# A change to a kernel

A Trainium2 kernel in Tile. Each change is traced through the code before it is run; then its result is given, and at the end why.

## The inputs

From the reference program:

~~~python
kernel_name = 'mk_conv_seq_d1_conv_nhwc128_f3ea0d'
~~~

The reference program's inputs, by name, type and shape:

~~~text
x: float32 [2, 256, 128, 128]
L0_conv_ln_t_w: float32 [128]
L0_conv_ln_t_b: float32 [128]
L0_conv_t_wi: float32 [384, 128]
L0_conv_t_bi: float32 [384]
L0_conv_t_wo: float32 [128, 128]
L0_conv_t_bo: float32 [128]
L0_conv_ln_f_w: float32 [128]
L0_conv_ln_f_b: float32 [128]
L0_conv_f_wi: float32 [384, 128]
L0_conv_f_bi: float32 [384]
L0_conv_f_wo: float32 [128, 128]
L0_conv_f_bo: float32 [128]
L0_conv_ln_n_w: float32 [128]
L0_conv_ln_n_b: float32 [128]
L0_conv_w1: float32 [512, 128]
L0_conv_b1: float32 [512]
L0_conv_w2: float32 [128, 512]
L0_conv_b2: float32 [128]
~~~

## The kernel

This version passes the check below. Parts that the changes do not touch are left out, as marked.

~~~python
import math
from contextlib import ExitStack
from functools import partial
import concourse.bass as bass
import concourse.tile as tile
from concourse import mybir
from concourse.masks import make_identity
from concourse._compat import with_exitstack
F32 = mybir.dt.float32
BF16 = mybir.dt.bfloat16
I32 = mybir.dt.int32
AF = mybir.ActivationFunctionType
ALU = mybir.AluOpType
AX = mybir.AxisListType
PSUM = bass.MemoryType.PSUM
DRAM = bass.MemoryType.DRAM
P = 128
H = 4
# ... lines 19 to 22 left out
NT = 4
GA = 8
GB = 16
RUN = 32
# ... lines 27 to 35 left out
def load_constants(ctx, tc, x, t_wiT, t_woT, f_wiT, f_woT, w1T, w2T, cols, rows):
    nc = tc.nc
    B, T, FB, C = x.shape
    k = Consts()
    k.NI = w1T.shape[1] // P
# ... lines 41 to 67 left out
    k.wiT.append(weight(f_wiT, 3 * C, "f_wiT_sb"))
    k.woT.append(weight(f_woT, C, "f_woT_sb"))
# ... lines 70 to 81 left out
def shifted_path(tc, k, x, out):
    nc = tc.nc
    B, T, FB, C = x.shape
    NI = k.NI
    NC_T = T // P
    scale = 1.0 / math.sqrt(D)
    with ExitStack() as ctx:
        gconst = ctx.enter_context(tc.tile_pool(name="gconst", bufs=1))
        xpool = ctx.enter_context(tc.tile_pool(name="gx", bufs=3))
        work = ctx.enter_context(tc.tile_pool(name="gwork", bufs=3))
        small = ctx.enter_context(tc.tile_pool(name="gsmall", bufs=6))
        ps_s = ctx.enter_context(tc.tile_pool(name="gps_s", bufs=2, space=PSUM))
        ps = ctx.enter_context(tc.tile_pool(name="gps", bufs=4, space=PSUM))
# ... lines 95 to 111 left out
        for i in (2, 7):
            t = gconst.tile([P, 1], F32, name=f"bqs{i}")
            nc.vector.tensor_scalar_mul(t, k.cols[:, i : i + 1], scale)
            bqs.append(t)
        def col(i):
            return k.cols[:, i : i + 1]
        def norm_transposed(src, w_col, b_col):
# ... lines 119 to 127 left out
            xp = ps.tile([P, NT * P], F32, name="xp", tag="ps")
# ... lines 129 to 136 left out
        def attention(src, dst, which, banks, mask, exp_after):
# ... lines 138 to 140 left out
            qp = ps.tile([P, NT * P], F32, name="qp", tag="ps")
            nc.tensor.matmul(qp, wi[:, 0:C], xnT, start=True, stop=True)
            qT = work.tile([P, NT * P], F32, name="qT")
            nc.scalar.activation(qT, qp, AF.Identity, bias=bqs[which], scale=scale)
            kp = ps.tile([P, NT * P], F32, name="kp", tag="ps")
            nc.tensor.matmul(kp, wi[:, C : 2 * C], xnT, start=True, stop=True)
            kT = work.tile([P, NT * P], F32, name="kT")
            nc.scalar.activation(kT, kp, AF.Identity, bias=col(c0 + 3), scale=1.0)
            vp = ps.tile([P, NT, C], F32, name="vp", tag="ps")
            for i in range(NT):
                nc.tensor.matmul(
                    vp[:, i], xnT[:, i * P : (i + 1) * P], wi[:, 2 * C : 3 * C], start=True, stop=True
                )
            v = work.tile([P, NT, C], F32, name="v")
            nc.vector.tensor_copy(v, vp)
            pT = {}
            for bi, (rows_, _) in enumerate(banks):
                nb = sum(len(ks) for _, _, ks in rows_)
                nr = len(rows_)
                for hp in range(H // 2):
                    sp = ps_s.tile([P, 2, 512], F32, name="sp")
                    for j in range(2):
                        nc.tensor.matmul(
                            sp[:, j, 0 : nb * P], ident_b, mask.rearrange("p a b -> p (a b)"),
                            start=True, stop=False,
                        )
                    for ri, (qi, n, ks) in enumerate(rows_):
                        for j in range(2):
                            r = slice((2 * hp + j) * D, (2 * hp + j + 1) * D)
                            nc.tensor.matmul(
                                sp[:, j, n * P : (n + len(ks)) * P],
# ... lines 172 to 176 left out
                    if nr == nb:
                        nc.vector.tensor_reduce(
                            nmax, sp[:, :, 0 : nb * P].rearrange("p j (n k) -> p j n k", k=P),
                            AX.X, ALU.max, negate=True,
                        )
                    else:
                        for ri, (_, n, ks) in enumerate(rows_):
                            nc.vector.tensor_reduce(
                                nmax[:, :, ri : ri + 1], sp[:, :, n * P : (n + len(ks)) * P],
# ... lines 186 to 189 left out
                    for j in range(2):
                        for ri, (_, n, ks) in enumerate(rows_):
                            e = nc.scalar.activation(
                                p[:, j, n * P : (n + len(ks)) * P],
                                sp[:, j, n * P : (n + len(ks)) * P],
# ... lines 195 to 214 left out
                    for j in range(2):
                        tp = ps.tile([P, 512], F32, name="tp", tag="ps")
                        for n in range(nb):
                            nc.tensor.transpose(
                                tp[:, n * P : (n + 1) * P], p[:, j, n * P : (n + 1) * P], k.ident
                            )
                        t = work.tile([P, nb * P], F32, name="pT", tag="pT", bufs=6)
                        if j == 0:
                            nc.vector.tensor_copy(t, tp[:, 0 : nb * P])
                        else:
                            nc.scalar.copy(t, tp[:, 0 : nb * P])
                        pT[bi, 2 * hp + j] = t
            op = ps.tile([P, NT * P], F32, name="op", tag="ps")
            for bi, (_, cols_) in enumerate(banks):
                for c, (ki, n, m, qi) in enumerate(cols_):
                    first = c == 0 or qi >= cols_[c - 1][3] + cols_[c - 1][2]
                    last = c == len(cols_) - 1 or cols_[c + 1][3] >= qi + m
                    for h in range(H):
# ... lines 233 to 239 left out
            yp = ps.tile([P, NT, C], F32, name="yp", tag="ps")
            for i in range(NT):
                nc.tensor.matmul(yp[:, i], oT[:, i * P : (i + 1) * P], wo, start=True, stop=True)
            nc.vector.tensor_tensor(dst, yp, dst, ALU.add)
        last_exp = [None]
        last_gelu = [None]
        def order_act(ins, after):
            if after is not None:
# ... lines 248 to 254 left out
        for s in range(seq_per):
            a = s * NC_T
            banks_t.append(([(a, 0, [a]), (a + 1, 1, [a, a + 1])], [(a, 0, 2, a), (a + 1, 2, 1, a + 1)]))
# ... lines 258 to 276 left out
        banks_f = [([(i, i, [i]) for i in range(NT)], [(i, i, 1, i) for i in range(NT)])]
        for b in range(B):
            x1v = k.x1[b].rearrange("t f c -> f t c")
            outv = out[b].rearrange("t f c -> f t c")
            for t0 in range(0, T, GB):
                xt = xpool.tile([P, GB, C], F32, name="xb", tag="x")
                nc.sync.dma_start(xt, x1v[:, t0 : t0 + GB, :])
                x2 = xpool.tile([P, GB, C], F32, name="x2", tag="x2", bufs=2)
                nc.gpsimd.tensor_tensor(
                    x2, xt, k.rows[:, 1:2, :].to_broadcast([P, GB, C]), ALU.add
                )
                after = last_gelu[0]
                for g in range(0, GB, NT):
                    attention(
                        lambda i: xt[:, g + i, :], x2[:, g : g + NT, :], 1, banks_f, mask_f, after
                    )
                after = last_exp[0]
                for g in range(0, GB, NT):
                    cur = x2[:, g : g + NT, :]
                    xnT = norm_transposed(lambda i: cur[:, i, :], 10, 11)
                    hT = work.tile([P, NI, NT * P], F32, name="hT", bufs=2)
                    for j in range(NI):
                        hp_ = ps.tile([P, NT * P], F32, name="hp", tag="ps")
                        nc.tensor.matmul(hp_, k.w1T[:, j * P : (j + 1) * P], xnT, start=True, stop=True)
                        e = nc.scalar.activation(hT[:, j, :], hp_, AF.Gelu, bias=col(12 + j), scale=1.0)
                        order_act(e, after)
                        last_gelu[0] = e.ins
                    res = work.tile([P, NT, C], F32, name="res")
                    nc.gpsimd.tensor_tensor(
                        res, cur, k.rows[:, 2:3, :].to_broadcast([P, NT, C]), ALU.add
                    )
                    zp = ps.tile([P, NT, C], F32, name="zp", tag="ps")
                    for i in range(NT):
                        for j in range(NI):
                            nc.tensor.matmul(
                                zp[:, i], hT[:, j, i * P : (i + 1) * P], k.w2T[:, j, :],
                                start=(j == 0), stop=(j == NI - 1),
                            )
                    nc.vector.tensor_tensor(res, zp, res, ALU.add)
                    nc.sync.dma_start(outv[:, t0 + g : t0 + g + NT, :], res)
def by_rows(t):
    return t.rearrange("p (t i q) -> p i t q", i=NT, q=D)
def by_tile(t):
    return t.rearrange("p (i t q) -> p i t q", i=NT, q=D)
class Group:
    four = None
# ... lines 323 to 328 stand in the diff
    def bias(self):
        pass
    def statistics(self):
        path, vector = self.path, self.path.vector
        self.mv = self.means()
        stats = path.small.tile([P, NT, 6], F32, name="stats")
        for i in range(NT):
            vector.bn_stats(stats[:, i, :], self.src()[:, i, :])
        for i in range(NT):
            vector.bn_aggr(self.mv[:, i, :], stats[:, i, :])
    def means(self):
        if self.four is None:
            return self.path.small.tile([P, NT, 2], F32, name="mv", bufs=16)
        if self is self.four.groups[0]:
            mvs = self.path.small.tile([P, NT * NT, 2], F32, name="mvs", bufs=3)
            self.four.mv = mvs[:, 0 : NT * len(self.four.groups)]
        return self.four.part(self.four.mv, self)
    def root(self):
        path, gpsimd = self.path, self.path.gpsimd
        self.rstd = path.small.tile([P, NT], F32, name="rstd", bufs=16)
        gpsimd.tensor_scalar(self.rstd, self.mv[:, :, 1], EPS, None, ALU.add)
        gpsimd.tensor_tensor(self.rstd, self.rstd, path.k.mhalf, ALU.pow)
    def root_by_scalar(self, to=None):
        path, n = self.path, self.mv.shape[1]
        ln = path.small.tile([P, n], F32, name=f"lnv{n}")
        path.scalar.activation(ln, self.mv[:, :, 1], AF.Ln, bias=path.eps)
        self.root0 = path.small.tile([P, n], F32, name="root0") if to is None else to
        path.scalar.activation(self.root0, ln, AF.Exp, scale=-0.5)
    def root_in_spare(self):
        path = self.path
        self.root_by_scalar(path.ps[path.banks["b2"]][:, BANK - self.mv.shape[1] :])
    def root_in_bank(self):
        path = self.path
        self.root_by_scalar(path.ps[path.banks["b2"]][:, 0 : self.mv.shape[1]])
    def refine(self):
        path, vector, y, n = self.path, self.path.vector, self.root0, self.mv.shape[1]
        t = path.small.tile([P, n], F32, name=f"vy{n}")
        vector.scalar_tensor_tensor(t, self.mv[:, :, 1], EPS, y, ALU.add, ALU.mult)
        vector.scalar_tensor_tensor(t, t, -0.5, y, ALU.mult, ALU.mult)
        if n == NT:
            self.rstd = path.small.tile([P, NT], F32, name="rstd", bufs=16)
        else:
            self.rstd = path.small.tile([P, NT * NT], F32, name="rstds", bufs=3)[:, 0:n]
        vector.scalar_tensor_tensor(self.rstd, t, 1.5, y, ALU.add, ALU.mult)
    def normalize(self):
        path, vector = self.path, self.path.vector
# ... lines 375 to 377 left out
        self.xh = xh.rearrange("p (t c w) -> p c t w", t=NT, w=row)[:, 0:H, :, 0:D]
# ... lines 379 to 385 left out
    def turn(self):
        path = self.path
        z = path.work.tile([P, H, P], F32, name="z", bufs=2)
# ... lines 389 to 391 left out
        self.turned = path.dram.tile([H, D, NT, P], F32, name="turned")
# ... lines 393 to 395 left out
        path = self.path
# ... lines 397 to 399 left out
        path = self.path
# ... lines 401 to 405 left out
    def turn_by_tensor(self, bank, engine):
        path = self.path
        self.turned = path.bank([P, NT, NT, D], "turn", bank)
# ... lines 409 to 413 left out
        to = self.xnT.rearrange("p (i t q) -> p t i q", i=NT, q=D)
        (engine.copy if engine is path.scalar else engine.tensor_copy)(to, self.turned)
# ... lines 416 to 421 left out
    def second_half(self):
        pass
    def second_function(self):
        pass
    def second_mask(self):
        pass
    def queries_keys(self):
        pass
    def take_query(self):
        pass
    def take_key(self):
        pass
    def values(self):
        pass
    def take_values(self):
        pass
    def weigh(self):
        pass
    def invert(self):
        pass
    def divide(self):
        pass
    def output(self):
        pass
    def finish(self):
        pass
class Four(Group):
    def __init__(self, path, groups):
        self.path, self.groups = path, groups
        for group in groups:
            group.four = self
    def part(self, tile, group):
        i = self.groups.index(group) * NT
        return tile[:, i : i + NT]
    def refine(self):
        super().refine()
        for group in self.groups:
            group.rstd = self.part(self.rstd, group)
class Attention(Group):
    which = None
    swapped = ()
    place = {}
    def bias(self):
        self.path.gpsimd.tensor_tensor(
            self.dst(), self.src(), self.path.k.orow[self.which].unsqueeze(1).to_broadcast([P, NT, P]), ALU.add
# ... lines 467 to 478 stand in the diff
        self.keys()
    def take_query(self):
# ... lines 481 to 500 stand in the diff
        path.scalar.activation(ln, self.rp, AF.Ln)
        self.r0 = path.work.tile([P, NT * P], F32, name="r0", bufs=2)
        path.scalar.activation(self.r0, ln, AF.Exp, scale=-1.0)
    def invert_exactly(self):
        self.r0 = None
        self.r = self.path.work.tile([P, NT * P], F32, name="ln", bufs=2)
        self.path.vector.reciprocal(self.r, self.rp)
    def divide(self):
        path, vector = self.path, self.path.vector
        if self.r0 is None:
            self.oT = path.work.tile([P, NT * P], F32, name="oT", bufs=2)
# ... lines 512 to 530 stand in the diff
    return slice(h * D, (h + 1) * D)
def product(path, out, weights, x, start=True, stop=True, turn=0):
    for c in range(P // D):
        path.tensor.matmul(out[rows_of(c)], weights[:, rows_of((c + turn) % NT)], x, start=start, stop=stop)
class OverTime(Attention):
    which = 0
    swapped = (1, 3)
    early, late = (1, 2), (0, 3)
# ... lines 539 to 545 stand in the diff
            )
    def take_values(self):
        path = self.path
# ... lines 549 to 562 stand in the diff
            self.s0[h][e : e + HALF, s, e:], self.kT[r, a + e : a + e + HALF], self.qT[r, a + e : a + 2 * P],
            start=True, stop=True,
        )
    def second_scores(self, h, s, e):
        r, a, q = rows_of(h), (2 * s + 1) * P, P - HALF - e
        self.path.tensor.matmul(
            self.s1[h][e : e + HALF, s, q:], self.kT[r, a + q : a + q + HALF], self.qT[r, a + q : a + P],
            start=True, stop=True,
        )
# ... lines 572 to 580 stand in the diff
            out=blk, in_=blk, compare_op=ALU.is_ge, fill=path.zero, base=base,
            pattern=[[0, 2], [0, H], [1, blk.shape[-1]]], channel_multiplier=-1,
        )
    def mask_first(self):
        self.mask(self.p0[:, :, :, 0:P])
    def mask_second(self):
        self.mask(self.p1[0:HALF, :, :, 0], -HALF)
        self.mask(self.p1[HALF:P, :, :, 0, 0:HALF])
    def add(self, s):
# ... lines 590 to 601 stand in the diff
                path.tensor.matmul(op[r, s, :], v[:, 2 * s, r], self.p0[:, s, h], start=True, stop=False)
            for h in range(H):
                r = rows_of(h)
                path.tensor.matmul(
                    op[r, s, P : 2 * P], v[:, 2 * s + 1, r], self.p1[:, s, h, 0], start=False, stop=True
                )
        self.op = op.rearrange("p s q -> p (s q)")
        self.rp = rp.rearrange("p s n q -> p (s n q)")
TIME_ORDER = """
    s310 s301 s011 s000 s300 s010 s001 f110 f201 f200 f111 f301 f101 f310 f000 f211
    f210 f100 f001 s111 f010 s311 s201 f300 f311 s211 f011 s100 s210 s101 s110 s200
""".split()
def time_scores(old, new):
    if new is not None:
        new.first_tiles()
    if old is not None:
        old.second_tiles()
    for kind, h, s, e in TIME_ORDER:
        if kind == "s" and old is not None:
            old.second_scores(int(h), int(s), int(e) * HALF)
        if kind == "f" and new is not None:
            new.first_scores(int(h), int(s), int(e) * HALF)
class OverBands(Attention):
    which = 1
# ... lines 626 to 632 stand in the diff
                a = i * P + e * (HALF - BAND)
                q = slice(a, a + HALF + BAND)
                for h in heads:
                    r = rows_of(h)
                    path.tensor.matmul(
                        self.sp[h][keys, q], self.kT[r, i * P + e * HALF : i * P + (e + 1) * HALF], self.qT[r, q],
                        start=True, stop=True,
                    )
    def first_function(self):
        path = self.path
        for h in range(H - self.by_vector, H):
            sp = self.sp[h].rearrange("p (i q) -> p i q", i=NT)
            path.vector.scalar_tensor_tensor(
                sp, sp, LIMIT, path.band.unsqueeze(1).to_broadcast([P, NT, P]), ALU.min, ALU.add
# ... lines 647 to 652 stand in the diff
            blk = self.p[:, h]
            for s in (1, -1):
                path.gpsimd.affine_select(
                    out=blk, in_=blk, compare_op=ALU.is_ge, fill=path.zero, base=BAND,
                    pattern=[[0, NT], [-s, P]], channel_multiplier=s,
                )
    def first_half(self):
        self.p = self.path.work.tile([P, H, NT, P], F32, name="pf", tag="p", bufs=3)
# ... lines 661 to 674 stand in the diff
                r = rows_of(h)
                path.tensor.matmul(self.op[r, c], self.v[:, i, r], self.p[:, h, i, :], start=True, stop=True)
class FeedForward(Group):
    last = False
    def bias(self):
        path = self.path
        path.gpsimd.tensor_tensor(
            self.dst(), self.src(), path.k.rows[:, 2:3, :].to_broadcast([P, NT, P]), ALU.add
        )
# ... lines 684 to 690 stand in the diff
        for j in js:
            path.scalar.activation(
# ... lines 693 to 698 stand in the diff
        self.hidden((0, 1))
    def first_function(self):
        self.gelus((0, 1))
    def second_half(self):
        self.hidden((2, 3))
    def second_function(self):
        self.gelus((2, 3))
# ... lines 706 to 714 stand in the diff
        if self.last:
            order[:2 * NI] = sorted(order[:2 * NI], key=lambda ij: ij[1] == NI - 1)
        for i, j in order:
            product(
                path, zp[i], self.hT[:, j, i * P : (i + 1) * P], path.k.w2T[:, j, :],
                start=(j == 0), stop=(j == NI - 1),
            )
    def divide(self):
        if self.last:
            for i in range(NT):
                dst = self.dst()[:, i]
                self.path.vector.tensor_tensor(dst, self.zps[i], dst, ALU.add)
# ... lines 727 to 732 stand in the diff
        self.tc, self.engine = tc, engine
    def __getattr__(self, name):
        emit = getattr(self.engine, name)
        def pinned(*args, **kwargs):
            return self.tc.keep_in_program_order(emit(*args, **kwargs))
        return pinned
class BoundedPath:
    def __init__(self, ctx, tc, k):
        self.tc, self.nc, self.k = tc, tc.nc, k
        self.xpool = ctx.enter_context(tc.tile_pool(name="xpool", bufs=3))
        self.work = ctx.enter_context(tc.tile_pool(name="work", bufs=3))
# ... lines 744 to 752 stand in the diff
        self.sync = InOrder(tc, tc.nc.sync)
        k.wf, k.bq, k.wn, k.orow = [], [], [], []
        self.dram = ctx.enter_context(tc.tile_pool(name="turns", bufs=3, space=DRAM))
        self.zero = 0.0
        self.once = once = ctx.enter_context(tc.tile_pool(name="once", bufs=1))
        self.tests = once.tile([P, 6], F32, name="tests")
        self.eps = once.tile([P, 1], F32, name="eps")
        tc.nc.vector.memset(self.eps, EPS)
        self.band = once.tile([P, P], F32, name="band")
        tc.nc.gpsimd.memset(self.band, 0.0)
        for s in (1, -1):
            tc.nc.gpsimd.affine_select(
# ... lines 765 to 775 stand in the diff
        sizes = dict(zip(names, shape[1:]))
        return flat.rearrange(f"p ({' '.join(names)}) -> p {' '.join(names)}", **sizes)
    @staticmethod
    def of_times(ap, i, f):
        o = ap.shape[0] // P
        return ap.rearrange("(o t q) f c -> o q t f c", o=o, q=D)[i % o][:, :, f]
    @staticmethod
    def of_bands(ap, a, n):
        return ap[a : a + n].rearrange("t (m q) c -> q (t m) c", q=D)
    def quad(self, held, name, bufs):
        held[name] = self.xpool.tile([P, NT, NT, P], F32, name=name, tag=name, bufs=bufs)
    def input_quad(self, held):
        self.inputs += 1
        if self.inputs % 5 == 0:
            held["x"] = self.k.x0
        else:
            self.quad(held, "x", 4)
    @staticmethod
    def longer(quad, i, a):
        return quad.rearrange("p s t c -> p (s t c)")[:, i * P - a : (i + 1) * P + D - a]
    def groups(self, x, out):
        nc, k = self.nc, self.k
        B, T, FB, C = x.shape
        NC_T = T // P
        for b in range(B):
            for f0 in range(0, FB, GA):
                held = {}
                def load(g, f0=f0, b=b, held=held):
                    if b == f0 == 0:
                        held["x"] = k.x0
                        return
                    if "x" not in held:
                        self.input_quad(held)
                    f = f0 + g // NC_T * NT
                    self.sync.dma_start(held["x"][rows_of(g)], self.of_times(x[b], g, slice(f, f + NT)))
                def store(g, f0=f0, b=b, held=held):
                    for i in range(NT if g % 2 else 0):
                        f = f0 + i // NC_T * NT + g
                        self.sync.dma_start(
                            self.of_times(k.x1[b], i, slice(f - 1, f + 1)), held["res"][rows_of(i), :, g - 1 : g + 1]
                        )
                def part(name, g, i=None, a=0, held=held):
                    if name == "res" and name not in held:
                        self.quad(held, "res", 2)
                    if name == "x" and name not in held:
                        self.input_quad(held)
                    if i is not None:
                        return self.longer(held[name], i * NT + g, a)
                    return held[name][:, :, g]
                for g in range(NT):
                    yield OverTime(self, partial(part, "x", g), partial(part, "res", g), partial(load, g), partial(store, g))
        for b in range(B):
            for r0 in range(0, T, RUN):
                run = []
                for t0 in range(r0, r0 + RUN, GB):
                    held = {}
                    def load(g, t0=t0, b=b, held=held):
                        if g == 0:
                            self.input_quad(held)
                            self.quad(held, "x2", 2 * RUN // GB)
                        self.sync.dma_start(
                            held["x"][rows_of(g)].rearrange("q g t c -> q (g t) c"),
                            self.of_bands(k.x1[b], t0 + NT * g, NT),
                        )
                    def store(g, t0=t0, b=b, held=held):
# ... lines 841 to 844 left out
                        for i in range(NT if (g + 1) % n == 0 else 0):
                            self.sync.dma_start(
                                self.of_bands(out[b], t0 + NT * i + g + 1 - n, n),
                                held["res"][rows_of(i), g + 1 - n : g + 1].rearrange("q g t c -> q (g t) c"),
                            )
                    def store_column(m, t0=t0, b=b, held=held):
                        to = out[b][t0 : t0 + GB].rearrange("(i g) (m q) c -> g m i q c", g=NT, q=D)
                        queue = self.scalar if m % 2 else self.sync
                        queue.dma_start(to[NT - 1, m], held["res"][:, NT - 1, m])
                    self.store_column = store_column
                    def part(name, g, i=None, a=0, held=held):
                        if name == "res" and name not in held:
                            self.quad(held, "res", 2)
                        if i is not None:
                            return self.longer(held[name], g * NT + i, a)
                        return held[name][:, g]
# ... lines 861 to 865 left out
    def warm(self, banks):
        for i in banks:
            n = 3 if i in (0, 1, 4, 5) else 2
            bank = self.bank([P, n, P], "warm", i)
            self.tensor.matmul(
                bank, self.k.ones, self.k.ident.unsqueeze(1).to_broadcast([P, n, P]), start=True, stop=True
            )
    def fold(self, a, engine):
# ... lines 874 to 876 left out
        engine.tensor_scalar(wf[:, 0:C], k.wiT[a][:, 0:C], col, 1.0 / math.sqrt(D), ALU.mult, ALU.mult)
        engine.tensor_scalar(wf[:, C : 3 * C], k.wiT[a][:, C : 3 * C], col, None, ALU.mult)
        k.wf.append(wf)
    def fold_products(self, a, bank):
        k, C = self.k, P
        self.bp = bank[:, 0:2]
# ... lines 883 to 887 left out
    def fold_bias(self, a):
        k = self.k
        bq = self.once.tile([P, 1], F32, name=f"bq{a}")
        self.vector.tensor_scalar(
            bq, self.bp[:, 0:1], k.cols[:, 5 * a + 2 : 5 * a + 3], 1.0 / math.sqrt(D), ALU.add, ALU.mult
        )
        k.bq.append(bq)
# ... lines 895 to 898 left out
    def fold_row(self, a):
# ... lines 900 to 904 left out
        k.orow.append(row)
    def fold_output(self, bank):
        self.op = self.halves(bank)[:, 0]
        for a in range(2):
            self.tensor.matmul(self.op[:, a], self.k.orow[a], self.k.woT[a], start=True, stop=True)
    def add_rows(self):
        self.vector.tensor_tensor(self.orow, self.op, self.k.rows[:, 0:2, :], ALU.add)
    def fold_back(self, a, engine):
        k = self.k
        wn = self.once.tile([P, P], F32, name=f"wn{a}")
        engine.tensor_scalar(wn, k.woT[a], -1.0, None, ALU.mult)
        k.wn.append(wn)
    def halves(self, bank):
        return bank.rearrange("p (u a q) -> p u a q", u=2, q=P)
    def square_keys(self):
        k, C = self.k, P
        self.squares = self.halves(self.ps[self.banks["b1"]])
        for a in range(2):
            wk = k.wf[a][:, C : 2 * C]
            self.tensor.matmul(self.squares[:, 0, a], wk, wk, start=True, stop=True)
        brp = self.squares[0:1, 1]
        for a in range(2):
            self.tensor.matmul(brp[:, a], k.bq[a], k.ident, start=True, stop=True)
        self.br = self.once.tile([1, 2, P], F32, name="br")
        self.scalar.copy(self.br, brp)
    def square_queries(self):
        k, C = self.k, P
        self.gq = [self.halves(self.ps[self.banks["a2"]])[:, 1, 0], self.squares[:, 1, 1]]
        for a in range(2):
            wq = k.wf[a][:, 0:C]
            self.tensor.matmul(self.gq[a], wq, wq, start=True, stop=False)
        for a in range(2):
            self.tensor.matmul(self.gq[a], self.br[:, a], self.br[:, a], start=False, stop=True)
    def take_squares(self):
        self.gs = self.once.tile([P, 2, 2, P], F32, name="gs")
        self.scalar.copy(self.gs[:, 0], self.squares[:, 0])
        for a in range(2):
            self.scalar.copy(self.gs[:, 1, a], self.gq[a])
    def test(self, a):
        k, vector, C = self.k, self.vector, P
        gk, gq = self.gs[:, 0, a], self.gs[:, 1, a]
        vector.tensor_tensor(gk, gq, gk, ALU.mult)
        for h in range(H):
            r = rows_of(h)
            vector.tensor_reduce(self.tests[r, 3 * a : 3 * a + 1], gk[r, r], AX.X, ALU.add)
        waste = self.small.tile([P, P], F32, name="waste", bufs=1)
        for j, w in ((1, k.wf[a][:, 2 * C : 3 * C]), (2, k.woT[a])):
# ... lines 952 to 958 stand in the diff
            vector.tensor_scalar(
                ok[:, 3 * a : 3 * a + 1], tp[:, 3 * a : 3 * a + 1], SAFE * SAFE / (C * (C + 1)), None, ALU.is_le
            )
            vector.tensor_scalar(
                ok[:, 3 * a + 1 : 3 * a + 3], tp[:, 3 * a + 1 : 3 * a + 3], LARGE, None, ALU.is_le
            )
        allok = self.once.tile([P, 1], F32, name="allok")
        vector.tensor_reduce(allok, ok, AX.X, ALU.min)
        self.flag = self.k.const.tile([P, 1], I32, name="flag")
        vector.tensor_copy(self.flag, allok)
    def fold_hidden(self, bank):
        k = self.k
        b1p = self.ps[bank][:, BANK - k.NI :]
        for j in range(k.NI):
            self.tensor.matmul(
                b1p[:, j : j + 1], k.w1T[:, j * P : (j + 1) * P], k.cols[:, 11:12], start=True, stop=True
            )
        k.b1 = self.once.tile([P, k.NI], F32, name="b1")
        self.vector.tensor_tensor(k.b1, b1p, k.cols[:, 12 : 12 + k.NI], ALU.add)
    def fold_first(self, half):
        k, n = self.k, self.k.NI * P // 2
        if half == 0:
            k.w1f = self.once.tile([P, k.NI * P], F32, name="w1f")
        c = slice(half * n, (half + 1) * n)
        self.gpsimd.tensor_scalar(k.w1f[:, c], k.w1T[:, c], k.cols[:, 10:11], None, ALU.mult)
    def start(self, groups):
        first, second, third, fourth, fifth = groups[:5]
        b = self.banks
        for group in groups[: 2 * NT]:
            group.load()
        self.warm((0, 1, 5, 2))
        first.statistics()
        self.fold(0, self.vector)
        first.root_by_scalar()
        first.refine()
        first.normalize_flat()
        first.turn_by_tensor(4, self.scalar)
        self.fold_products(0, self.ps[0])
        self.warm((7,))
        second.statistics()
        self.fold_bias(0)
        second.root_by_scalar()
        self.fold_value(0)
        Attention.place = dict(qp=2, kp=3, vp0=6, vp1=7)
        first.queries_keys()
# ... lines 1004 to 1017 left out
        self.fold_products(1, self.ps[7])
# ... lines 1019 to 1022 left out
        Attention.place = dict(qp=b["b3"], kp=b["b1"], vp0=b["b0"], vp1=b["b2"])
# ... lines 1024 to 1029 left out
        first.mask_first()
        second.queries_keys()
        second.take_query()
        second.take_key()
        third.normalize_flat()
        second.values()
        second.take_values()
        fifth.statistics()
        fifth.root()
        self.hand_banks_on()
    def hand_banks_on(self):
        b = self.banks
        self.banks = dict(
            a1=b["b3"], a2=b["a2"], b0=b["a0"], b3=b["a3"], a0=b["a1"], a3=b["b1"], b1=b["b0"], b2=b["b2"]
        )
    def run(self, x, out):
        groups = list(self.groups(x, out))
        def do(n, *names):
            if 0 <= n < len(groups):
                for name in names:
                    getattr(groups[n], name)()
        def at(n, kind):
            return 0 <= n < len(groups) and isinstance(groups[n], kind)
        def do_at(n, kind, *names):
            if at(n, kind):
                do(n, *names)
        run0 = [i for i in range(len(groups)) if at(i, OverBands)][: RUN // NT]
        times = range(3 * NT, run0[-1] + 1)
        fours = {i + NT - 1: Four(self, groups[i : i + NT]) for i in times[::NT]}
        sets = [Four(self, groups[i:j]) for i, j in ((5, 8), (8, 10), (10, 12))]
        A, k = RUN // NT, self.k
        early = [i for i in range(3, len(groups)) if at(i, FeedForward) and at(i - 3, OverBands)]
        def statistics_of_feed(n):
            if n + 5 in early:
                do(n + 5, "statistics")
            if at(n + 4, FeedForward) and n + 4 not in early:
                do(n + 4, "statistics", "root")
        groups[-1].last = True
        ff = [i for i in range(len(groups)) if at(i, FeedForward)][2:]
        self.start(groups)
        for n in range(len(groups) + 2):
            feeds = [at(n - 2 + i, FeedForward) for i in range(5)]
            bands = [at(n - 2 + i, OverBands) for i in range(5)]
            turn = feeds[2] and bands[1]
            old, new = (groups[i] if at(i, OverTime) else None for i in (n, n + 1))
            if bands[2] and feeds[1]:
                self.scalar.preload_act_table_set(EXP_SET)
            if n + 4 in early:
                do(n + 4, "root")
            do(n, "first_half", "first_function", "first_mask")
            if n == 0:
                do(3, "normalize_flat")
            if 2 < n < 6:
                do(n + 6, "statistics")
            if n + 2 * NT in times:
                do(n + 2 * NT, "statistics")
            if old is not None or new is not None:
                time_scores(old, new)
                b = self.banks
                Attention.place = dict(yp=b["b0"], rp=b["b3"], op=b["a1"], qp=b["a2"], kp=b["b1"], vp0=b["b0"], vp1=b["b2"])
            else:
                Attention.place = {}
            if old is not None:
                old.second_weights(old.late)
                if n + 2 < TURNED:
                    groups[n + 2].turn_by_tensor(b["b0"], self.vector)
                if n < 2:
                    self.vector.memset(groups[2 * NT].src()[n * HALF :, 0, 0:1], 0.0)
                    do(2 * NT + 2 * n, "load")
                    do(2 * NT + 2 * n + 1, "load")
                if n == 0:
                    do(5, "statistics")
                    self.fold_output(self.ps[b["b3"]])
                    self.fold_hidden(b["b3"])
                    self.add_rows()
                if n == run0[0] - 1:
                    self.square_queries()
                do(n - 2, "output")
            if new is not None:
                new.first_weights(new.early[:1])
            if old is not None:
                old.second_weights(old.early)
                old.mask_second()
                old.add(0)
                old.add(1)
            if new is not None:
                new.first_weights(new.early[1:])
            if n == 1:
                sets[0].root_in_spare()
                sets[0].refine()
            if n in (3, 5):
                sets[n // 2].root_in_bank()
            if n + 2 * NT in fours:
                fours[n + 2 * NT].root_in_bank()
            if n == run0[0] - 1:
                self.take_squares()
            if turn:
                do(n, "second_half", "second_function")
# ... lines 1128 to 1137 left out
            for i in {0: (), 1: (), 2: (14, 15), 3: (16, 17)}.get(n, (n + 14,)):
# ... lines 1139 to 1142 left out
            if old is not None:
# ... lines 1144 to 1157 left out
            if new is not None:
# ... lines 1159 to 1172 left out
            if n in run0:
                do(n, "bias")
            if not bands[2] and old is None:
# ... lines 1176 to 1186 left out
            if n == run0[0] - 2:
                self.square_keys()
            if n in run0[3:5]:
                self.fold_first(n - run0[3])
# ... lines 1191 to 1196 left out
            if new is not None:
                new.mask_first()
            if not bands[2] and not turn and old is None:
# ... lines 1200 to 1202 left out
            if old is not None or new is not None:
# ... lines 1204 to 1206 left out
        path = BoundedPath(ctx, tc, k)
# ... lines 1208 to 1228 left out
def kernel(**inputs):
# ... lines 1230 to 1233 left out
    C = a["x"].shape[-1]
# ... lines 1235 to 1238 left out
    arrays = {
# ... lines 1240 to 1247 left out
        "rows": np.stack([a["t_bo"], a["f_bo"], a["b2"]]),
# ... lines 1249 to 1251 left out
    args = [
        nc.dram_tensor(k, v.shape, mybir.dt.from_np(v.dtype), kind="ExternalInput").ap()
        for k, v in arrays.items()
    ]
    args.append(nc.dram_tensor("out", a["x"].shape, F32, kind="ExternalOutput").ap())
# ... lines 1257 to 1260 left out
~~~

## The check

Each version is built for the chip and then run in the instruction-level simulator with its race detector on. The run must end, and the outputs must be finite and agree with the reference within bounds. A version can fail by a data race, a semaphore race, a deadlock, NaN or inf, wrong values, a read of memory that it has not written, or a refusal by the build. The simulator fills memory that was never written with NaN and refuses most reads of bytes that still belong to an earlier tile. Tile gives a tile its slot at its first write; tiles of one tag take their slots in the order in which the code first writes them, while other ready work may be reordered; a deadlock over slots is found when the kernel is built. The race detector takes semaphore waits and drains, with what follows from them, as order. Queue order serves between TensorE's matmuls and transposes, except in the row-tile case below; on another engine it does not order a compute instruction's write after an earlier compute instruction's read, whatever the distance. It also counts as data races, when nothing orders them, two engines on one PSUM bank and 32-partition quadrant, reads included; two matmuls from different row tiles of one tiling mode into one bank and quadrant; and two Pool instructions in which different Q7 cores both read or both write the same 16 partitions, the cores being counted from each operand's start partition. A wait on an engine's compute instruction covers its earlier compute instructions. Most reads of SBUF or PSUM bytes last written under another tensor's name are refused, padding included.

## Change 1, to the kernel above

~~~diff
--- before.py
+++ after.py
@@ -323,6 +323,19 @@
     def __init__(self, path, src, dst, before=None, store=None):
         self.path, self.src, self.dst = path, src, dst
         self.before, self.store = before, store
+        self.taken = {}
+    def take(self, name, shape, i=None):
+        free = self.path.free
+        if i is None:
+            i = free[0]
+        if i in free:
+            free.remove(i)
+        self.taken[name] = i
+        return self.path.bank(shape, name, i)
+    def give(self, *names):
+        for name in names:
+            if name in self.taken:
+                self.path.release(self.taken.pop(name))
     def load(self):
         if self.before is not None:
             self.before()
@@ -467,12 +480,12 @@
         )
     def queries(self):
         path = self.path
-        self.qp = path.bank([P, NT * P], "qp", self.place.get("qp", path.held.pop("qp", None)))
+        self.qp = self.take("qp", [P, NT * P], self.place.get("qp"))
         product(path, self.qp, path.k.wf[self.which][:, 0:P], self.xnT)
     def keys(self):
         path = self.path
         wf = path.k.wf[self.which]
-        self.kp = path.bank([P, NT * P], "kp", self.place.get("kp"))
+        self.kp = self.take("kp", [P, NT * P], self.place.get("kp"))
         product(path, self.kp, wf[:, P : 2 * P], self.xnT)
     def queries_keys(self):
         self.queries()
@@ -481,20 +494,23 @@
         path = self.path
         self.qT = path.work.tile([P, NT * P], F32, name="qT")
         path.scalar.activation(self.qT, self.qp, AF.Identity, bias=path.k.bq[self.which], scale=1.0)
+        self.give("qp")
     def take_key(self):
         path = self.path
         self.kT = path.work.tile([P, NT * P], F32, name="kT")
         path.scalar.copy(self.kT, self.kp)
+        self.give("kp")
     def values(self):
         path = self.path
         wv = path.k.wf[self.which][:, 2 * P : 3 * P]
-        self.vp = path.bank([P, NT, P], "vp", self.place.get("vp"))
+        self.vp = self.take("vp", [P, NT, P], self.place.get("vp"))
         for i in range(NT):
             product(path, self.vp[:, i], self.xnT[:, i * P : (i + 1) * P], wv, turn=2 if i in self.swapped else 0)
     def take_values(self):
         path = self.path
         self.v = path.work.tile([P, NT, P], F32, name="v", bufs=4)
         path.scalar.copy(self.v, self.vp)
+        self.give("vp")
     def invert(self):
         path = self.path
         ln = path.work.tile([P, NT * P], F32, name="ln", bufs=2)
@@ -512,19 +528,22 @@
             u = path.work.tile([P, NT * P], F32, name="u", bufs=2)
             vector.tensor_tensor(by_rows(u), by_tile(self.op), by_tile(self.r), ALU.mult)
             vector.tensor_scalar(self.oT, u, -1.0, None, ALU.mult)
+            self.give("rp", "op")
             return
         vector.tensor_tensor(self.rp, self.rp, self.r0, ALU.mult)
         u = path.work.tile([P, NT * P], F32, name="u", bufs=2)
         vector.scalar_tensor_tensor(u, self.rp, 2.0, self.r0, ALU.subtract, ALU.mult)
         self.oT = path.work.tile([P, NT * P], F32, name="oT", bufs=2)
         vector.tensor_tensor(by_rows(self.oT), by_tile(self.op), by_tile(u), ALU.mult)
+        self.give("rp", "op")
     def output(self):
         path = self.path
-        self.yp = path.bank([P, NT, P], "yp", self.place.get("yp", path.held.pop("yp", None)))
+        self.yp = self.take("yp", [P, NT, P], self.place.get("yp"))
         for i in range(NT):
             product(path, self.yp[:, i], self.oT[:, i * P : (i + 1) * P], path.k.wn[self.which])
     def finish(self):
         self.path.vector.tensor_tensor(self.dst(), self.yp, self.dst(), ALU.add)
+        self.give("yp")
         if self.store is not None:
             self.store()
 def rows_of(h):
@@ -539,7 +558,7 @@
     def values(self):
         path = self.path
         wv = path.k.wf[self.which][:, 2 * P : 3 * P]
-        self.vp = [path.bank([P, 2, P], "vp", self.place.get(f"vp{s}")) for s in range(2)]
+        self.vp = [self.take(f"vp{s}", [P, 2, P], self.place.get(f"vp{s}")) for s in range(2)]
         for i in range(NT):
             product(
                 path, self.vp[i // 2][:, i % 2], self.xnT[:, i * P : (i + 1) * P], wv, turn=2 if i in self.swapped else 0
@@ -549,14 +568,15 @@
         self.v = path.work.tile([P, NT, P], F32, name="v", bufs=4)
         for s in range(2):
             path.scalar.copy(self.v[:, 2 * s : 2 * s + 2], self.vp[s])
+            self.give(f"vp{s}")
     def first_tiles(self):
         path = self.path
         self.p0 = path.work.tile([P, 2, H, 2 * P], F32, name="p0", tag="p", bufs=3)
-        self.s0 = {h: path.bank([P, 2, 2 * P], "sp", path.banks[f"a{h}"]) for h in range(H)}
+        self.s0 = {h: self.take(f"s0{h}", [P, 2, 2 * P], path.banks[f"a{h}"]) for h in range(H)}
     def second_tiles(self):
         path = self.path
         self.p1 = path.work.tile([P, 2, H, 2, P], F32, name="p1", tag="h", bufs=2)
-        self.s1 = {h: path.bank([P, 2, P], "sp", path.banks[f"b{h}"]) for h in range(H)}
+        self.s1 = {h: self.take(f"s1{h}", [P, 2, P], path.banks[f"b{h}"]) for h in range(H)}
     def first_scores(self, h, s, e):
         r, a = rows_of(h), 2 * s * P
         self.path.tensor.matmul(
@@ -572,9 +592,11 @@
     def first_weights(self, heads):
         for h in heads:
             self.path.scalar.activation(self.p0[:, :, h], self.s0[h], AF.Exp)
+            self.give(f"s0{h}")
     def second_weights(self, heads):
         for h in heads:
             self.path.scalar.activation(self.p1[:, :, h, 0], self.s1[h], AF.Exp)
+            self.give(f"s1{h}")
     def mask(self, blk, base=0):
         path = self.path
         path.gpsimd.affine_select(
@@ -590,12 +612,12 @@
         self.path.gpsimd.tensor_tensor(self.p1[:, s, :, 1], self.p1[:, s, :, 0], self.p0[:, s, :, P : 2 * P], ALU.add)
     def weigh(self):
         path, v = self.path, self.v
-        rp = path.bank([P, 2, 2, P], "rp", self.place.get("rp"))
+        rp = self.take("rp", [P, 2, 2, P], self.place.get("rp"))
         for n in range(2):
             for h in range(H):
                 w = self.p1[:, :, h, 1] if n else self.p0[:, :, h, 0:P]
                 path.tensor.matmul(rp[rows_of(h), :, n], path.k.ones[:, 0:D], w, start=True, stop=True)
-        op = path.bank([P, 2, 2 * P], "op", self.place.get("op"))
+        op = self.take("op", [P, 2, 2 * P], self.place.get("op"))
         for s in range(2):
             for h in range(H):
                 r = rows_of(h)
@@ -626,7 +648,7 @@
     by_vector = 1
     def scores(self, heads):
         path = self.path
-        self.sp = {h: path.bank([P, NT * P], "sp") for h in heads}
+        self.sp = {h: self.take(f"sp{h}", [P, NT * P]) for h in heads}
         for i in range(NT):
             for e in range(2):
                 keys = slice(e * HALF, (e + 1) * HALF)
@@ -647,6 +669,7 @@
             )
         for h in range(H):
             path.scalar.activation(self.p[:, h].rearrange("p i q -> p (i q)"), self.sp[h], AF.Exp)
+            self.give(f"sp{h}")
     def first_mask(self):
         path = self.path
         for h in range(H - self.by_vector):
@@ -661,14 +684,13 @@
         self.scores(range(H))
     def weigh(self):
         path = self.path
-        path.held = {"yp": path.turn_of_bank()}
-        self.rp = path.bank([P, NT * P], "rp")
+        self.rp = self.take("rp", [P, NT * P])
         for h in range(H):
             path.tensor.matmul(
                 self.rp[rows_of(h), :], path.k.ones[:, 0:D], self.p[:, h].rearrange("p i q -> p (i q)"),
                 start=True, stop=True,
             )
-        self.op = path.bank([P, NT * P], "op")
+        self.op = self.take("op", [P, NT * P])
         for i in range(NT):
             c = slice(i * P, (i + 1) * P)
             for h in range(H):
@@ -684,7 +706,7 @@
     def hidden(self, js):
         path = self.path
         for j in js:
-            self.hp[j] = path.bank([P, NT * P], "hp")
+            self.hp[j] = self.take(f"hp{j}", [P, NT * P])
             product(path, self.hp[j], path.k.w1f[:, j * P : (j + 1) * P], self.xnT)
     def gelus(self, js):
         path = self.path
@@ -693,6 +715,7 @@
                 by_rows(self.hT[:, j, :]), by_tile(self.hp[j]), AF.Gelu,
                 bias=path.k.b1[:, j : j + 1], scale=1.0,
             )
+            self.give(f"hp{j}")
     def first_half(self):
         self.hp = {}
         self.hT = self.path.work.tile([P, self.path.k.NI, NT * P], F32, name="hT", tag="h", bufs=2)
@@ -706,9 +729,9 @@
     def weigh(self):
         path, NI = self.path, self.path.k.NI
         if self.last:
-            zp = [path.bank([P, P], "zp") for i in range(NT)]
+            zp = [self.take(f"zp{i}", [P, P]) for i in range(NT)]
         else:
-            self.zp = path.bank([P, NT, P], "zp")
+            self.zp = self.take("zp", [P, NT, P])
             zp = [self.zp[:, i] for i in range(NT)]
         self.zps = zp
         order = [(i, j) for i in range(NT) for j in range(NI)]
@@ -727,6 +750,7 @@
                 self.path.store_column(i)
         else:
             self.path.vector.tensor_tensor(self.dst(), self.zp, self.dst(), ALU.add)
+            self.give("zp")
         self.store()
 class InOrder:
     def __init__(self, tc, engine):
@@ -744,9 +768,8 @@
         self.small = ctx.enter_context(tc.tile_pool(name="small", bufs=6))
         ps = ctx.enter_context(tc.tile_pool(name="ps", bufs=1, space=PSUM))
         self.ps = [ps.tile([P, BANK], F32, name=f"bank{i}", tag=f"bank{i}") for i in range(8)]
-        self.next_bank = 0
+        self.free = list(range(8))
         self.inputs = 0
-        self.held = {}
         self.banks = dict(zip(("a1", "a2", "b0", "b3", "a0", "a3", "b1", "b2"), range(8)))
         self.tensor, self.vector = InOrder(tc, tc.nc.tensor), InOrder(tc, tc.nc.vector)
         self.scalar, self.gpsimd = InOrder(tc, tc.nc.scalar), InOrder(tc, tc.nc.gpsimd)
@@ -765,11 +788,12 @@
                 out=self.band, in_=self.band, compare_op=ALU.is_ge, fill=-1e30, base=BAND,
                 pattern=[[-s, P]], channel_multiplier=s,
             )
-    def turn_of_bank(self):
-        i, self.next_bank = self.next_bank, (self.next_bank + 1) % 8
-        return i
-    def bank(self, shape, name, i=None):
-        flat = self.ps[self.turn_of_bank() if i is None else i][:, 0 : math.prod(shape[1:])]
+    def release(self, i):
+        if i in self.free:
+            self.free.remove(i)
+        self.free.append(i)
+    def bank(self, shape, name, i):
+        flat = self.ps[i][:, 0 : math.prod(shape[1:])]
         if len(shape) == 2:
             return flat
         names = "abc"[: len(shape) - 1]
@@ -952,7 +976,7 @@
             self.scalar.activation(waste, w, AF.Square, accum_out=self.tests[:, 3 * a + j : 3 * a + j + 1])
     def verdict(self):
         vector, C = self.vector, P
-        tp = self.bank([P, 6], "tp")
+        tp = self.bank([P, 6], "tp", self.free[0])
         self.tensor.matmul(tp, self.k.ones, self.tests, start=True, stop=True)
         ok = self.once.tile([P, 6], F32, name="ok")
         for a in range(2):
~~~

### Trace

1. Hunks in order.
- `Group.__init__`: adds `taken`, `take` (picks `free[0]` when `i is None`, removes `i` if present) and `give` (calls `release`).
- `queries`, `keys`, `values`: `qp`, `kp`, `vp` come from `take`; the `held.pop("qp")` fallback goes. `take_query`, `take_key`, `take_values` give after the ScalarE read.
- `divide` gives `rp`, `op`; `output` takes `yp`; `finish` gives it.
- `OverTime`: `vp0`, `vp1`, `s0h`, `s1h`, `rp`, `op` are taken with the old index argument and given after their reads.
- `OverBands`: `sp0..3`, `rp`, `op` come from `free[0]`; the `held` reservation for `yp` goes.
- `FeedForward`: `hp{j}`, `zp`, `zp{i}` come from `free[0]`; `zp{i}` are never given.
- `BoundedPath`: `free = list(range(8))` replaces `next_bank` and `held`; `release` appends to the tail; `bank` needs `i`.
- `verdict`: `tp` views `self.free[0]` without removing it.
No shape, pool tag, dtype, engine or semaphore line changes. Only PSUM bank numbers move.

2. Can a new bank number produce a race? All eight banks are Tile tiles: `ps.tile([P, BANK], F32, name=f"bank{i}", tag=f"bank{i}")`, written under one name each, and `bank` returns views of them. Tile derives waits from accesses in written order, so two engines on one bank are serialised. A bad choice makes a later writer overwrite a live value in order, which shows as wrong or non-finite values rather than a race. The exception is two matmuls of different row tiles of one tiling mode in one bank and quadrant, taken in step 4.

3. Can `give` come before the last read? `qp`, `kp`, `vp` are given after their single copy. `s0h`, `s1h` and `sp{h}` are given after `Exp`; the vector `scalar_tensor_tensor` on `sp` for h = 3 precedes that loop. `hp{j}` is given after `Gelu`; `yp` and `zp` after the add; `op` after the multiply in both branches of `divide`. `rp` is read in `invert` and in `divide`, and is given at the end of `divide`. Each printed give follows the last printed read, and any later taker emits its write after that read.

4. Row tiles in `scores`: `self.kT[r, ...]` with `r = rows_of(h)` makes each head a row tile. Four successive `take` calls each remove their bank, so `sp0..sp3` are four distinct banks. A bank given by head h and retaken by another head has the `Exp` read between the two matmuls, and the new write waits on that read. The Trainium skill, "PSUM — Partial Sum Buffer", requires synchronisation between row tiles on one bank; this wait supplies it.

5. Does the explicit phase leave `free` sound? In `start`, `place = dict(qp=2, kp=3, vp0=6, vp1=7)`: `take` removes 2, `give` appends it, and `free` becomes [0,1,3,4,5,6,7,2]. With explicit indices the bank numbers equal the old ones, whatever `free` holds. `release` removes before it appends, so no duplicate arises. Once every taken name is given, all eight numbers are back.

6. Can `free` list a live bank? Yes, when two explicit holders share a number: `place` has `yp=b["b0"]` and `vp0=b["b0"]`, `rp=b["b3"]`, `op=b["a1"]`, and these overlap the score banks. If holder B takes a bank before holder A's `give` of the same number, `free` lists it while B is live. For printed explicit holders, no take lies between A's last read and its give, and B's write must follow that read in the passing code. `first_tiles` and `second_tiles` take before writing, at the head of `time_scores`. There `s1` takes `b0` at trip n while `do(n - 2, "output")` reuses `b0` after `second_weights(old.late)` has given heads 0 and 3, which is a clean order. A stale entry matters only when a use of `free[0]` coincides with it.

7. Where do free and explicit takes meet? Let L be the last `OverTime` group, so `run0[0] = L + 1`.
- n = L − 1: `new` is L, `place` is explicit; every attention take through `place` is as before; the exception is `vp` of an `OverBands` group at n = L. `place` has no key "vp", so that take uses `free[0]`, where the old code used the round-robin.
- n = L: `do(n, "first_half")` is the no-op of `OverTime`; `place` is still explicit.
- n = L + 1: `scores` takes four banks from `free`, `place = {}`.
At such a `values` call the explicitly held banks are absent from `free`, and `take_values` gives the bank back. The lines that call `values` in `run` are left out.

8. Untracked users. `square_keys` at n = L − 1 writes `self.ps[self.banks["b1"]]`; `square_queries` at n = L writes `gq` into `banks["a2"]` and `squares[:, 1, 1]`; `take_squares` reads both at n = L. None passes through `take`, so `free` can list these banks. Is a `free[0]` take possible between `square_keys` and `take_squares`? In trip L the printed calls between them, among them `time_scores`, `second_weights`, `output` with explicit `yp`, the masks and `root_in_bank`, make no `free[0]` take. The rest of trip L − 1 after `square_keys` is partly left out.

9. `root_in_bank` writes `root0` to `banks["b2"]` untracked, when `n + 8 in fours`. `times` ends at `run0[-1] = L + 8`, so the last such trip is n = L, and none falls in the pure round of free takes. `vp1=b["b2"]` is the explicit user there and is unchanged. The `refine` call that reads `root0` is left out.

10. Can `free` run empty (`free[0]` failing while tracing)? At n = L + 1 four score banks are taken; the holders left over are at most `rp`, `op` of one group, `yp` of another and one projection, eight in all. A middle bands trip: `first_half` takes 4, `first_function` gives 4 at once, then `rp`, `op`, `yp`, `qp`, `kp`, `vp` total at most 6 plus carried ones. The old round-robin of eight passed, which bounds values written and still unread at eight; free takes are made at the write and given at the read, so their count follows the same bound. A feed group: `hp0`, `hp1` are taken and given, then `hp2`, `hp3`, then `zp`. The last group takes four `zp{i}` and keeps them, with only trailing calls after it.

11. Accumulation. `zp` uses `start=(j == 0)` per `i`, with groups in sequence in one bank; for `last` the order interleaves, and `zp0..zp3` are four distinct banks. The same page states that a first matmul clears the bits of its own bank only, so the groups stay apart.

12. `verdict`: `tp` is written by one matmul with `start=True` and read by the next vector lines, with no take in between. `free[0]` is the bank released longest ago. The call site is left out. Any other caller of `bank` without `i`, or of `held`, would lie in left-out lines; the printed callers `warm` and `turn_by_tensor` pass an index.

13. Forecast. No printed line shows a give before a read, a shared row-tile bank or an empty list. The riskiest new access is the `free[0]` take of `vp` for the first `OverBands` groups beside the untracked `squares`, `gq` and `root0`; it is closed, as far as printed, by `if i in free: free.remove(i)` for held banks and `self.free.append(i)` for just-released ones. A miss there would give wrong values. A pass is expected.

Verdict before the run: it passes the check (chance of passing: 66 in 100).

### Result

The version read memory that it had not written, or went out of bounds.

~~~text
RuntimeError: Attempt to read data for psum tensor bank7_115 (id: 8) accessed memory that's partially uninitialized
~~~

## Trying a fix

The message says that a read of `bank7` met PSUM bytes never written. `hand_banks_on` maps `b2` to itself, so bank 7 always serves `b2`. Its printed writers there, `s1[2]` and `vp1`, fill 256 columns; `root_in_bank` and `fold_products` write within those, `root_in_spare` only a few at the end, and `warm((7,))` 2 * 128 = 256. `OverBands.scores` writes only a band of each 128-column tile, yet `first_function` reads all 512. The old rotation evidently gave bank 7 a full writer first; `i = free[0]` likely makes it a score bank first. The upper half must be written once. The other six rotating banks pass through `kp`, and bank 1 holds `qp`, both 512 wide. `warm` already initialises banks, so it suits, leaving the free list alone.

~~~diff
--- before.py
+++ after.py
@@ -890,5 +890,5 @@
     def warm(self, banks):
         for i in banks:
-            n = 3 if i in (0, 1, 4, 5) else 2
+            n = 4 if i == 7 else 3 if i in (0, 1, 4, 5) else 2
             bank = self.bank([P, n, P], "warm", i)
             self.tensor.matmul(
~~~

`warm((7,))` now writes 4 * 128 = 512 columns, exactly the bank, with ones, before `vp1` and the folds use it. Stale scores outside the band are then finite and masked as before. No tile or space is added. The remaining risk is a second fault behind this one: `root0` or the squares, which the free list does not track, may be overwritten by a `free[0]` take in a left-out order. A pass is more likely than not. Chance of passing: 77 in 100.

The patched version passed the check.

The run confirms that bank 7's unwritten columns were the fault and that nothing behind them fails the check; the patched version was not run on a chip. The patch cures it: the upper half now holds ones before any score tile is read. It gives up none of the change and adds no order beyond a wider warm-up write. That the rotation had given bank 7 a full writer, and that `free[0]` made it a score bank, were guesses at left-out call order. One phrase of the try is too strong: `s1[2]` spans 256 columns but does not fill them, since `second_scores` starts the second key half at column `q` = `HALF` of each block.

## Why change 1 failed

The simulator fills unwritten memory with NaN and here refused to read it, so each bank that can hold `self.sp[h]` needs every column written before `first_function` reads it. `scores` itself does not supply that: for each key half it writes `HALF + BAND` columns per block, and `Exp` reads the whole bank. Before the change, earlier full-width writers and the narrower warm-up were enough for the banks that the rotation handed out.

Chip harm is unclear. The Trainium skill, "PSUM — Partial Sum Buffer", says that data persists between kernels, so old bytes would be read there. `affine_select` replaces the gaps for heads 0 to 2; for head 3 they pass through `ALU.min` and the added band.

The trace in hindsight. Step 2 set the wrong frame: a bad choice "shows as wrong or non-finite values rather than a race". It left out a first read of unwritten columns.

Step 4 tested `scores` only for row tiles, and step 7 noted "`scores` takes four banks from `free`" without comparing the written slice with the full read. No step used the extents in `warm` or the fixed `b2=b["b2"]`, and none followed where bank 7 stood in `free`.

Step 9 called `vp1` "the explicit user" of `b2`; `s1` for head 2 is another. Step 5 printed a list that never arises: `queries_keys` takes 2 and 3 before `take_query` gives 2 back, so 3 cannot keep its place in `free`. Step 13 called the risk of `vp` beside the untracked `squares`, `gq` and `root0` closed by the lines of `take` and `release`. Those three never pass through `take`, so these lines do not close it. The patched version passed; an overwrite would not give this message.

To carry over. When a change reassigns PSUM banks, find each tile that matmuls write partly and an engine reads whole. For every bank it can now receive, list the partitions and columns written before that first read, warm-up writes included.
